# A change to a kernel

A Trainium2 kernel in raw Bass. Each change is traced through the code before it is run; then its result is given, and at the end why.

## The inputs

From the reference program:

~~~python
kernel_name = 'mk_macaron_d1_jaxref_r2_a7ff87'
~~~

The reference program's inputs, by name, type and shape:

~~~text
L0_attn_x: float32 [1, 4096, 1024]
L0_attn_W_in: float32 [2048, 1024]
L0_attn_conv_w: float32 [1024, 4]
L0_attn_conv_b: float32 [1024]
L0_attn_W_xproj: float32 [96, 1024]
L0_attn_W_dt: float32 [1024, 64]
L0_attn_b_dt: float32 [1024]
L0_attn_A_log: float32 [1024, 16]
L0_attn_Dskip: float32 [1024]
L0_attn_W_out: float32 [1024, 1024]
L0_ffn_weight: float32 [1024, 1024]
L0_ffn_bias: float32 [1024]
~~~

## The kernel

This version passes the check below. Parts that the changes do not touch are left out, as marked.

~~~python
from contextlib import ExitStack
import concourse.bass as bass
from concourse import mybir
ALU = mybir.AluOpType
ACT = mybir.ActivationFunctionType
AX_X = mybir.AxisListType.X
F32 = mybir.dt.float32
F16 = mybir.dt.float16
I32 = mybir.dt.int32
RADD = bass.bass_isa.ReduceOp.add
RABSMAX = bass.bass_isa.ReduceOp.absmax
P = 128
L, D = 4096, 1024
NS = 16
R = 64
G = D // P
HALF = 512
# ... lines 18 to 20 left out
T2 = 256
C2 = L // T2
TT2 = T2 // P
# ... lines 24 to 30 left out
def wait(eng, sem, count):
    if isinstance(count, int) and count <= 0:
        return
    eng.wait_ge(sem, count)
def wait_alone(eng, sem, count):
    if not isinstance(count, int):
        eng.wait_ge(sem, 1)
    wait(eng, sem, count)
def row_stats(dve, nc, row, stats, mv, vn, idle, chain, ready, read, k):
    for h in range(2):
        ins = nc.vector.bn_stats(stats[:, 6 * h:6 * h + 6], row[:, h * HALF:(h + 1) * HALF])
    ins.then_inc(chain, 1)
# ... lines 43 to 47 left out
    nc.vector.tensor_scalar(vn[:, 0:1], mv[:, 1:2], EPS, 1.0 / (XS * XS), ALU.add, ALU.mult)
    nc.vector.tensor_scalar(vn[:, 1:2], mv[:, 0:1], -1.0, None, ALU.mult).then_inc(ready, 1)
def row_scale(pool, nc, vn, minus_half, sn, ready, chain, done, used, k):
# ... lines 51 to 54 left out
    nc.gpsimd.tensor_tensor(sn[:, 1:2], vn[:, 1:2], sn[:, 0:1], ALU.mult).then_inc(done, 1)
def first_pass(nc, sem, ins, tern, wu_all, consts, ident, split_dram, dram):
    with ExitStack() as ctx:
        def sb(name, shape, dt=F32):
            return ctx.enter_context(nc.sbuf_tensor(name, shape, dt))
        wx = sb("wx", [P, G, R + 2 * NS])
        wdt = sb("wdt", [R, D])
        half_bias = sb("half_bias", [P, D])
# ... lines 63 to 71 left out
        xz = [sb(f"xz{i}", [P, 2, 2, G, T2], F16) for i in range(2)]
# ... lines 73 to 85 left out
        dtu = [late2[:, (2 + i) * T1:(3 + i) * T1] for i in range(2)]
# ... lines 87 to 100 left out
        minus_half = consts["minus_half"]
# ... lines 102 to 107 left out
        const_loaded, const_done = sem("const_loaded1"), sem("const_done1")
# ... lines 109 to 111 left out
        w_loaded = [sem(f"w_loaded{i}") for i in range(3)]
# ... lines 113 to 140 left out
        def last(k):
            return isinstance(k, int) and k + 1 >= L // P
# ... lines 143 to 152 left out
        def had_u(i, j):
            before = i if j else i - 1
            return not isinstance(i, int) or 0 <= before < C1
        ITEMS, PER_STEP = 24, 3
        def w_items(i, j):
            if not isinstance(i, int) or i > 0:
                return []
            first = ((i + 1) * TT1 + j) * PER_STEP
            return [(t, t // 8, t % 4, t % 8 >= 4) for t in range(first, first + PER_STEP)]
# ... lines 162 to 180 left out
        with nc.Block() as block:
            @block.sync
            def _(sp):
                loads = [(wx[:], ins["W_xproj"].rearrange("(g p) m -> p g m", p=P)), (wdt[:], ins["W_dt"]),
                         (half_bias[:], ins["bias"].partition_broadcast(P)),
                         (conv_w[:], ins["conv_w"].rearrange("(g p) k -> p g k", p=P)),
                         (conv_b[:], ins["conv_b"].rearrange("(g p) -> p g", p=P)),
                         (dt_b[:], ins["b_dt"].rearrange("(g p) -> p g", p=P)),
                         (dskip[:], ins["Dskip"].rearrange("(g p) -> p g", p=P))]
                def load_x(k, b, row):
                    wait_alone(sp, xn_done[0], k - 1)
                    wait_alone(sp, xb_done, k - 1)
                    sp.dma_start(xin[b][:], ins["x"][bass.ds(row, P), :]).then_inc(x_loaded[b], 16)
                sources = [ins["W_in"].rearrange("(k p) m -> p k m", p=P)[:, :, 0:D],
                           ins["W_in"].rearrange("(k p) m -> p k m", p=P)[:, :, D:2 * D],
                           ins["W_out"].rearrange("(k p) m -> p k m", p=P)]
                def load_w(t):
                    if t < ITEMS:
                        wait(sp, w_item_done, t - 2)
                        sp.dma_start(w_stage[t % 3].rearrange("p (k m) -> p k m", k=2),
                                     sources[t // 8][:, 2 * (t % 4):2 * (t % 4) + 2, :]).then_inc(w_loaded[t % 3], 16)
                def store_w(t, m, q):
                    wait(sp, w_item_done, t + 1)
                    sp.dma_start(split_dram[m - 1].rearrange("p (a k m) -> p a k m", a=2, k=G)[:, :, 2 * q:2 * q + 2, :],
                                 w_parts[t % 2]).then_inc(parts_stored[t % 2], 16)
                load_x(0, 0, 0)
                for i in range(2):
                    sp.dma_start(ffn_stage[:, i * 4 * D:(i + 1) * 4 * D].rearrange("p (k m) -> p k m", k=4),
                                 ins["W_ffn"].rearrange("(k p) m -> p k m", p=P)[:, 4 * i:4 * i + 4, :]
                                 ).then_inc(ffn_loaded[i], 16)
                with nc.allow_non_contiguous_dma(reason="small constants"):
                    for dst, src in loads:
                        sp.dma_start(dst, src).then_inc(const_loaded, 16)
                load_x(1, 1, P)
                for t in range(PER_STEP):
                    load_w(t)
                def s_stores(d, j, phase):
                    for v, kind, g in s_units(j, phase, "xcy") + s_units_before(j, phase):
                        if kind == "x":
                            wait_alone(sp, s_free[v % 2], d * NU + v // 2 + 1)
                            sp.dma_start(dram["b"][bass.ds(d * 2, 2)].rearrange("h n t -> n h t"),
                                         xdbl[R:R + NS, :].rearrange("n (h t) -> n h t", h=2)).then_inc(b_stored, 16)
                        if kind == "c":
                            wait_alone(sp, s_free[v % 2], d * NU + v // 2 + 1)
                            with nc.allow_non_contiguous_dma(reason="64 bytes a token"):
                                sp.dma_start(dram["ct"][bass.ds(d * T1, T1), :].rearrange("(t p) n -> p t n", p=P),
                                             ct[:]).then_inc(ct_stored, 16)
                        if kind == "y" and g % 2:
                            wait_alone(sp, s_free[v % 2], d * NU + v // 2 + 1)
                            sp.dma_start(dram["y0"][bass.ds(d * T1, T1), (g - 1) * P:(g + 1) * P].rearrange(
                                "(t p) n -> p t n", p=P), y0[g // 2 % 2]).then_inc(y0_stored[g // 2 % 2], 16)
                        if kind == "d":
                            wait_alone(sp, dt_done, d * G + g + 1)
                            wait_alone(sp, dtu_done, d * G + g + 1)
                            for name, tile in (("dt", dt), ("dtu", dtu)):
                                sp.dma_start(dram[name][bass.ds(d * 2, 2), :, g].rearrange("h p t -> p h t"),
                                             tile[g % 2][:].rearrange("p (h t) -> p h t", h=2)
                                             ).then_inc(dt_stored[g % 2], 16)
                def step(i, par, j, f_on, u_on, s_on):
# ... lines 240 to 243 left out
                    for t, m, q, split in w_items(i, j):
                        if split and m:
                            store_w(t, m, q)
                        load_w(t + PER_STEP)
                    if f_on:
                        wait_alone(sp, x1_done, k * 2 + 2)
                        sp.dma_start(dram["x1"][bass.ds(k * P, P), :], x1[j % 2][:]).then_inc(x1_stored[j % 2], 16)
# ... lines 251 to 255 left out
                    if f_on and j == TT1 - 1:
                        for b in range(2):
                            wait_alone(sp, tr_split[b], k * 2 + 2)
                        for a in range(2):
                            sp.dma_start(dram["xz"][bass.ds(f * 2, 2), a].rearrange("h p n -> p h n"),
# ... lines 261 to 272 left out
            def _(pool):
                def prologue():
                    nc.gpsimd.memset(consts["one"], 1.0)
# ... lines 276 to 286 left out
                def s_work(d, dpar, j, phase):
                    for v, kind, g in s_units_before(j, phase):
# ... lines 289 to 291 left out
                        nc.gpsimd.tensor_tensor(dtu[g % 2], dt[g % 2][:], u[dpar][:, g, :], ALU.mult).then_inc(dtu_done, 1)
                def step(i, par, j, f_on, u_on, s_on):
                    k = (i + 1) * TT1 + j
                    if f_on:
# ... lines 296 to 298 left out
                        if isinstance(k, int) and k == 0:
                            pool.wait_ge(const_done, 1)
                        nc.gpsimd.tensor_tensor(x1[j % 2][:], xin[j % 2][:], half_bias[:], ALU.add).then_inc(xb_done, 1)
# ... lines 302 to 318 left out
            def _(act):
                def normalise(n, src, k):
                    wait(act, scale_ready[n], k + 1)
                    wait(act, tr_full[1], k * 2 - 1 + n)
                    nc.scalar.activation(xn[n][:], src, ACT.Identity, bias=sn[n][:, 1:2],
                                         scale=sn[n][:, 0:1]).then_inc(xn_done[n], 1)
                def high(n, k, dst, b):
                    wait(act, tr_full[b], k * 2 + n + 1)
                    nc.scalar.activation(dst, p_tr[b][:].rearrange("p (g t) -> p g t", g=4), ACT.Copy).then_inc(hi_done[b], 1)
                def u_work(i, g):
# ... lines 329 to 331 left out
                    nc.scalar.activation(up[g % 2][:, 3:3 + T1], p_u[g % 2][:], ACT.Copy,
                                         scale=consts["u_scale"]).then_inc(up_done, 1)
# ... lines 334 to 340 left out
                def s_work(d, j, phase):
                    for v, kind, g in s_units(j, phase, "xd"):
# ... lines 343 to 348 left out
                        if kind == "d":
# ... lines 350 to 352 left out
                            nc.scalar.activation(rel[g % 2], p_s[v % 2][:], ACT.Relu, bias=dt_b[:, g:g + 1])
                            nc.scalar.activation(ex[g % 2], p_s[v % 2][:], ACT.Abs, bias=dt_b[:, g:g + 1]
                                                 ).then_inc(s_free[v % 2], 1)
                            wait(act, s_free[v % 2], d * NU + v // 2 + 1)
                            nc.scalar.activation(ex[g % 2], ex[g % 2], ACT.Exp, scale=-1.0).then_inc(exp_done, 1)
                            wait(act, exp_done, q + 1)
                            nc.scalar.activation(lg[g % 2], ex[g % 2], ACT.Ln, bias=1.0).then_inc(ln_done, 1)
                def prologue():
                    normalise(0, xin[0][:], 0)
                    act.wait_ge(const_loaded, 16 * 7)
                    nc.scalar.mul(half_bias[:], half_bias[:], 0.5).then_inc(const_done, 1)
                    for h in range(2):
                        act.wait_ge(tern_step, 3 + h)
                        nc.scalar.activation(tern[:, 4 * h:4 * h + 4, :].rearrange("p k m -> p (k m)"),
                                             ffn_stage[:, h * 4 * D:(h + 1) * 4 * D], ACT.Copy, bias=-ROUND
                                             ).then_inc(tern_done, 1)
                def w_high(i, j):
                    for t, m, q, split in w_items(i, j):
                        if split:
                            act.wait_ge(factor_done, m + 1)
                            act.wait_ge(w_loaded[t % 3], (t // 3 + 1) * 16)
# ... lines 374 to 416 left out
            def _(dve):
                def low(n, k, src_hi, dst, b):
                    wait(dve, hi_done[b], k * 2 + n + 1)
                    nc.vector.tensor_tensor(dst, p_tr[b][:].rearrange("p (g t) -> p g t", g=4), src_hi,
                                            ALU.subtract).then_inc(tr_split[b], 1)
                def conv(i, g):
                    q = i * G + g
                    src, dst = up[g % 2], acc[g % 2]
                    nc.vector.tensor_copy(src[:, 0:3], halo[:, g, :]).then_inc(conv_chain, 1)
# ... lines 426 to 428 left out
                    nc.vector.tensor_scalar(dst[:], src[:, 0:T1], conv_w[:, g, 0:1], conv_b[:, g:g + 1],
                                            ALU.mult, ALU.add).then_inc(conv_chain, 1)
                    for tap in (1, 2):
                        wait(dve, conv_chain, q * 4 + 1 + tap)
                        nc.vector.scalar_tensor_tensor(out=dst[:], in0=src[:, tap:tap + T1], scalar=conv_w[:, g, tap:tap + 1],
                                                       in1=dst[:], op0=ALU.mult, op1=ALU.add).then_inc(conv_chain, 1)
                    nc.vector.tensor_copy(halo[:, g, :], src[:, T1:T1 + 3])
                    wait(dve, conv_chain, q * 4 + 4)
                    nc.vector.scalar_tensor_tensor(out=dst[:], in0=src[:, 3:3 + T1], scalar=conv_w[:, g, 3:4],
                                                   in1=dst[:], op0=ALU.mult, op1=ALU.add).then_inc(conv_done, 1)
                def s_work(d, dpar, j, phase):
                    for v, kind, g in s_units(j, phase, "cy") + s_units_before(j, phase):
# ... lines 441 to 453 left out
                        if kind == "d":
                            wait(dve, dt_done, q)
                            wait(dve, exp_done, q + 1)
                            nc.vector.tensor_scalar(res[:], ex[g % 2], 1.0, -1.0, ALU.add, ALU.add).then_inc(sp_chain, 1)
# ... lines 458 to 461 left out
                            nc.vector.tensor_tensor(res[:], lg[g % 2], res[:], ALU.add).then_inc(sp_chain, 1)
# ... lines 463 to 465 left out
                            nc.vector.tensor_tensor(dt[g % 2][:], res[:], rel[g % 2], ALU.add).then_inc(dt_done, 1)
                def times_dskip(d, dpar, g):
# ... lines 468 to 470 left out
                    nc.vector.tensor_scalar(ud[g % 2][:], u[dpar][:, g, :], dskip[:, g:g + 1], None,
                                            ALU.mult).then_inc(ud_done, 1)
                steps = [0]
                def link(ins_):
                    steps[0] += 1
                    ins_.then_inc(w_small, 1)
# ... lines 477 to 480 left out
                def prologue():
# ... lines 482 to 484 left out
                    for h in range(2):
                        dve.wait_ge(ffn_loaded[h], 16)
                        ins_ = nc.vector.tensor_reduce(part[:, 3, h:h + 1], ffn_stage[:, h * 4 * D:(h + 1) * 4 * D], AX_X,
                                                       ALU.add, apply_absolute_value=True)
                    link(ins_)
                    over_quarters(3, 2, ALU.add)
                    dve.wait_ge(whole_done, 1)
                    link(nc.vector.tensor_scalar(tmp[:, 3, 0:1], whole[:, 3, 1:2], 1.0 / (D * D), None, ALU.mult))
                    link(nc.vector.tensor_scalar(tmp[:, 3, 1:2], tmp[:, 3, 0:1], EPS_FFN, None, ALU.add))
                    link(nc.vector.reciprocal(tmp[:, 3, 2:3], tmp[:, 3, 1:2]))
                    nc.vector.tensor_scalar(consts["ffn_scale"], tmp[:, 3, 0:1], 0.5 / XS, None, ALU.mult)
                    for h in range(2):
                        w = ffn_stage[:, h * 4 * D:(h + 1) * 4 * D]
                        nc.vector.tensor_scalar(w, w, tmp[:, 3, 2:3], -1.0, ALU.mult, ALU.max).then_inc(tern_step, 1)
                    for h in range(2):
                        w = ffn_stage[:, h * 4 * D:(h + 1) * 4 * D]
                        dve.wait_ge(tern_step, 1 + h)
                        nc.vector.tensor_scalar(w, w, 1.0, ROUND, ALU.min, ALU.add).then_inc(tern_step, 1)
                    dve.wait_ge(const_loaded, 16 * 7)
                def factor(m):
# ... lines 505 to 509 left out
                    if m == 0:
                        link(nc.vector.tensor_scalar(consts["u_scale"], tmp[:, 0, 1:2], 1.0 / (WS * XS), None, ALU.mult))
                    if m == 1:
                        link(nc.vector.tensor_scalar(consts["half_z"], tmp[:, 1, 1:2], 0.5 / (WS * XS), None, ALU.mult))
                    if m == 2:
                        link(nc.vector.tensor_scalar(consts["out_scale"], tmp[:, 2, 1:2], consts["half_z"], 1.0 / WS,
                                                     ALU.mult, ALU.mult))
                    nc.vector.tensor_scalar(tmp[:, m, 2:3], tmp[:, m, 3:4], WS, None, ALU.mult).then_inc(factor_done, 1)
                    dve.wait_ge(factor_done, m + 1)
                def w_work(i, j):
                    for t, m, q, split in w_items(i, j):
                        if not split:
                            dve.wait_ge(w_loaded[t % 3], (t // 3 + 1) * 16)
# ... lines 523 to 527 left out
                        else:
                            if q == 0:
                                factor(m)
                            hi, lo = ((w_parts[t % 2][:, a] if m else wu[a][:, 2 * q:2 * q + 2, :]) for a in range(2))
                            dve.wait_ge(w_hi_done, m * 4 + q + 1)
                            nc.vector.scalar_tensor_tensor(out=lo, in0=w_stage[t % 3].rearrange("p (k m) -> p k m", k=2),
                                                           scalar=tmp[:, m, 2:3], in1=hi,
                                                           op0=ALU.mult, op1=ALU.subtract).then_inc(w_item_done, 1)
                def step(i, par, j, f_on, u_on, s_on):
# ... lines 537 to 552 left out
                    if f_on:
                        wait(dve, xb_done, k + 1)
                        for h in range(2):
                            wait(dve, ffn_full, k * 2 + h + 1)
                            nc.vector.scalar_tensor_tensor(out=x1[j % 2][:, h * HALF:(h + 1) * HALF], in0=p_ffn[h][:],
                                                           scalar=consts["ffn_scale"],
                                                           in1=x1[j % 2][:, h * HALF:(h + 1) * HALF],
                                                           op0=ALU.mult, op1=ALU.add).then_inc(x1_done, 1)
# ... lines 561 to 578 left out
            def _(pe):
# ... lines 580 to 587 left out
                def ffn(k):
                    wait(pe, x1_done, k * 2)
                    for h in range(2):
                        for g in range(G):
                            if h == 0 and g % 4 == 0:
                                if isinstance(k, int) and k == 0:
# ... lines 594 to 609 left out
                def s_work(d, dpar, j, phase):
                    for v, kind, g in s_units(j, phase):
                        wait(pe, s_free[v % 2], d * NU + v // 2)
                        ps = p_s[v % 2]
                        if kind == "x":
                            if isinstance(d, int) and d == 0:
                                pe.wait_ge(const_loaded, 16 * 7)
# ... lines 617 to 636 left out
                def step(i, par, j, f_on, u_on, s_on):
# ... lines 638 to 648 left out
                    if u_on:
                        if j == 0:
                            for b in range(2):
                                wait(pe, tr_split[b], (i * TT1 + TT1) * 2)
                            if isinstance(i, int) and i == 0:
# ... lines 654 to 657 left out
                    if s_on:
                        s_work(i - 1, 1 - par, j, 3)
                    if u_on:
                        u_product(i, par, 2 * j + 1)
                drive(pe, step, prologue)
def second_pass(nc, sem, ins, tern, consts, ident, split_dram, dram, out):
    with ExitStack() as ctx:
        def sb(name, shape, dt=F32):
            return ctx.enter_context(nc.sbuf_tensor(name, shape, dt))
        wz = sb("wz", [P, 2, G, D], F16)
        wo = sb("wo", [P, 2, G, D], F16)
# ... lines 669 to 680 stand in the diff
        x1 = [sb(f"x1_2{t}", [P, D]) for t in range(TT2)]
        q = [sb(f"q{i}", [P, HALF]) for i in range(2 * TT2)]
        tokt = sb("tokt", [P, 2, G, P], F16)
        xn = sb("xn_2", [P, D])
        o = [sb(f"o{i}", [P, HALF]) for i in range(2)]
        small = sb("small2", [P, 48])
        stats, mv, vn, sn = small[:, 0:12], small[:, 12:14], small[:, 14:16], small[:, 16:18]
        gs = [small[:, 20 + 8 * t:28 + 8 * t] for t in range(TT2)]
        def banks(name, n, shape=(P, HALF)):
            return [ctx.enter_context(nc.psum_tensor(f"{name}{i}", list(shape), F32)) for i in range(n)]
        p_da = banks("p_da", 2)
# ... lines 692 to 698 stand in the diff
        xz_loaded = sem("xz2_loaded")
        x1_loaded = [sem(f"x1_2_loaded{t}") for t in range(TT2)]
        da_done, dbu_done, scan_done, carry_done = (sem(n) for n in ("da_done", "dbu_done", "scan_done", "carry_done"))
        ht_full = [sem(f"ht_full{t}") for t in range(TT2)]
        y_added = [sem(f"y_added{t}") for t in range(TT2)]
        g_full = [sem(f"g_full{i}") for i in range(2)]
        g_free = [sem(f"g_free{i}") for i in range(2)]
        th_done, gate_done = sem("th_done"), sem("gate_done")
        tok_chain, tok_scale, y_scaled, hi_done = (sem(n) for n in ("tok_chain", "tok_scale", "y_scaled", "hi2_done"))
        ln_chain, stats_ready, pow_done, scale_ready, xn_done = (
            sem(n) for n in ("ln2_chain", "stats2_ready", "pow2_done", "scale2_ready", "xn2_done"))
# ... lines 710 to 716 left out
        def flags(i):
            if isinstance(i, int):
                return 2 <= i, 1 <= i <= C2, i < C2
            return True, True, True
        def sequence(i):
            return [(n, *unit) for n in range(NS) for on, table in zip(flags(i), (FFN, OUT, ZED)) if on
                    for unit in table.get(n, [])]
        def base(i):
            if isinstance(i, int) and i < 2:
                return i * 2
            if isinstance(i, int) and i == C2 + 1:
                return base(C2) + 8
            return (i - 2) * 10 + 11
        def place(i, kind, t, x):
            at = [u[1:] for u in sequence(i)].index((kind, t, x))
# ... lines 732 to 737 stand in the diff
            body(1, 1)
            with eng.Fori(0, (C2 - 4) // 2) as turn:
                body(turn * 2 + 2, 0)
                body(turn * 2 + 3, 1)
            for i in range(C2 - 2, C2 + 2):
                body(i, i % 2)
        with nc.Block() as block:
            @block.sync
# ... lines 746 to 752 stand in the diff
                                     ).then_inc(dt_loaded[par], 16)
                    with nc.allow_non_contiguous_dma(reason="64 bytes a token"):
                        sp.dma_start(ct[par][:], dram["ct"][bass.ds(c * T2, T2), :].rearrange("(t p) n -> p t n", p=P)
                                     ).then_inc(dt_loaded[par], 16)
                def load_y(c, par):
                    if not (isinstance(c, int) and c < 2):
                        b, m = place(c - 1, "t", 1, 1)
                        wait_alone(sp, g_full[b], m + 1)
# ... lines 761 to 767 stand in the diff
                                 .to_broadcast([P, NB * T2])).then_inc(b_loaded[s], 16)
                def load_xz(c):
                    if not (isinstance(c, int) and c == 0):
                        b, m = place(c - 1, "z", 1, 1)
                        wait_alone(sp, g_full[b], m + 1)
                    for a in range(2):
                        sp.dma_start(xz[:, a].rearrange("p k t -> p (k t)"),
                                     dram["xz"][bass.ds(c, 1), a].rearrange("c p n -> p (c n)")).then_inc(xz_loaded, 16)
# ... lines 776 to 792 stand in the diff
                def body(i, par):
                    e_on, c_on, z_on = flags(i)
                    for n in range(NS):
                        if z_on and n % NB == 0:
                            if n + NB < NS:
# ... lines 798 to 805 stand in the diff
                            load_x1(i - 1, n // 5)
                        if c_on and n == 15:
                            store(i - 1, 0, 0)
                        if z_on and more(i) and n == 9:
                            load_y(i + 1, 1 - par)
                        if z_on and more(i) and n == 11:
                            load_xz(i + 1)
                drive(sp, body, prologue)
                for x in range(2):
# ... lines 815 to 835 stand in the diff
                    for x in range(2):
                        b, m = place(c, "z", t, x)
                        wait(pool, g_free[b], m + 1)
                        half = y[cpar][t][:, x * HALF:(x + 1) * HALF]
                        nc.gpsimd.tensor_tensor(half, q[2 * t + x][:], half, ALU.mult).then_inc(gate_done, 1)
                def add_bias(c, t):
                    wait(pool, xn_done, c * TT2 + t + 1)
                    nc.gpsimd.tensor_tensor(x1[t][:], x1[t][:], half_bias[:], ALU.add).then_inc(xb_done, 1)
                def finish(i, c, t, x):
                    b, m = place(i, "f", t, x)
                    wait(pool, g_free[b], m + 1)
                    wait(pool, xb_done, c * TT2 + t + 1)
                    nc.gpsimd.tensor_tensor(o[x][:], o[x][:], x1[t][:, x * HALF:(x + 1) * HALF], ALU.add).then_inc(fin_done, 1)
                def body(i, par):
                    e_on, c_on, z_on = flags(i)
# ... lines 851 to 860 stand in the diff
                            if n == 1:
                                finish(i - 1, i - 2, 0, 1)
                            if n in (4, 5):
                                finish(i, i - 2, 1, n - 4)
                        if c_on:
                            if n in (2, 3):
                                gate(i - 1, 1 - par, n - 2)
                            if n in (9, 14):
                                row_scale(pool, nc, vn, consts["minus_half"], sn, stats_ready, pow_done, scale_ready,
                                          xn_done, (i - 1) * TT2 + n // 14)
                            if n == 11:
                                if isinstance(i, int) and i == 1:
                                    pool.wait_ge(bias_done, 1)
                                add_bias(i - 1, 0)
                            if n == 15:
                                finish(i, i - 1, 0, 0)
                drive(pool, body, prologue)
# ... lines 878 to 889 stand in the diff
                    for p in pairs:
# ... lines 891 to 897 stand in the diff
                    b, m = place(i, "z", t, x)
                    wait(act, g_full[b], m + 1)
                    wait(act, gate_done, (i - 1) * 4 + 2 * t + 2)
                    nc.scalar.activation(q[2 * t + x][:], p_g[b][:], ACT.Tanh, scale=consts["half_z"]).then_inc(th_done, 1)
                def high(i, kind, t):
                    for x in range(2):
                        b, m = place(i, kind, t, x)
                        wait(act, g_full[b], m + 1)
                        nc.scalar.activation(tokt[:, 0, 4 * x:4 * x + 4, :], p_g[b][:].rearrange("p (g t) -> p g t", g=4),
                                             ACT.Copy).then_inc(hi_done, 1)
                def scale_y(c, cpar, t):
                    wait(act, tok_scale, c * TT2 + t + 1)
                    nc.scalar.activation(y[cpar][t][:], y[cpar][t][:], ACT.Copy, scale=gs[t][:, 3:4]).then_inc(y_scaled, 1)
                def ffn_out(i, c, t, x):
# ... lines 912 to 914 left out
                    nc.scalar.activation(o[x][:], p_g[b][:], ACT.Copy, scale=consts["ffn_scale"]).then_inc(g_free[b], 1)
                def normalise(i, c, t):
                    wait(act, scale_ready, c * TT2 + t + 1)
                    if not (isinstance(i, int) and i == 1 and t == 0):
                        b, m = place(i if t else i - 1, "n", 1 - t, 1)
                        wait(act, g_full[b], m + 1)
                    nc.scalar.activation(xn[:], x1[t][:], ACT.Identity, bias=sn[:, 1:2], scale=sn[:, 0:1]).then_inc(xn_done, 1)
                def body(i, par):
                    e_on, c_on, z_on = flags(i)
                    c = i - 1
                    for n in range(NS):
                        if z_on:
                            decays(i, par, n, (0, 1))
                        if e_on and n in (1, 2):
                            ffn_out(i, i - 2, 1, n - 1)
                        if c_on and n in (14, 15):
                            ffn_out(i, c, 0, n - 14)
                        if z_on and n in (3, 4, 9, 10):
# ... lines 933 to 938 stand in the diff
                            if n in (4, 7):
                                high(i, "t", n // 7)
                            if n == 9:
                                normalise(i, c, 0)
                            if n in (12, 15):
                                high(i, "n", n // 15)
                            if n == 14:
                                normalise(i, c, 1)
                drive(act, body, prologue)
# ... lines 948 to 966 stand in the diff
                            wait(dve, y_loaded[par], (c - par) * 16 + 32)
                        else:
                            wait(dve, y_added[t], c * NS + n)
                        wait(dve, ht_full[t], c * NS + n + 1)
                        nc.vector.scalar_tensor_tensor(out=y[par][t][:], in0=p_ht[t][:], scalar=ct[par][:, t, n:n + 1],
                                                       in1=y[par][t][:], op0=ALU.mult, op1=ALU.add).then_inc(y_added[t], 1)
                def silu_part(i, t, x):
                    b, m = place(i, "z", t, x)
                    wait(dve, th_done, i * 4 + 2 * t + x + 1)
                    nc.vector.scalar_tensor_tensor(out=q[2 * t + x][:], in0=q[2 * t + x][:], scalar=1.0, in1=p_g[b][:],
                                                   op0=ALU.add, op1=ALU.mult).then_inc(g_free[b], 1)
# ... lines 978 to 984 left out
                def add_product(i, t, x):
# ... lines 986 to 990 left out
                    half = x1[t][:, x * HALF:(x + 1) * HALF]
                    nc.vector.scalar_tensor_tensor(out=half, in0=p_g[b][:], scalar=gs[t][:, 4:5], in1=half,
                                                   op0=ALU.mult, op1=ALU.add).then_inc(g_free[b], 1)
                def token_scale(c, cpar, t):
                    k = (c * TT2 + t) * 4
                    wait(dve, gate_done, c * 4 + 2 * t + 2)
                    nc.vector.tensor_reduce(gs[t][:, 0:1], y[cpar][t][:], AX_X, ALU.max,
# ... lines 998 to 1005 left out
                    nc.vector.tensor_scalar(gs[t][:, 4:5], gs[t][:, 1:2], consts["out_scale"], 1.0 / WS, ALU.mult, ALU.mult)
                    wait(dve, tok_chain, k + 4)
                    nc.vector.tensor_scalar(gs[t][:, 3:4], gs[t][:, 2:3], WS, None, ALU.mult).then_inc(tok_scale, 1)
                def body(i, par):
                    e_on, c_on, z_on = flags(i)
                    for n in range(NS):
                        if c_on and n in (6, 7, 11, 12):
                            add_product(i, n // 11, (n - 6) if n < 8 else n - 11)
                        if z_on:
# ... lines 1015 to 1018 left out
                        if n and z_on:
# ... lines 1020 to 1038 left out
            def _(pe):
                def turn_state(c, n):
                    wait(pe, scan_done, c * (NS * 4) + n * 4 + 4)
# ... lines 1042 to 1046 left out
                def unit(i, par, kind, t, x):
# ... lines 1048 to 1051 left out
                    if kind in "tn":
                        if kind == "t":
                            src = y[1 - par][t]
                            wait(pe, y_scaled, (i - 1) * TT2 + t + 1)
                        else:
                            src = xn
                            wait(pe, xn_done, (i - 1) * TT2 + t + 1)
                        for k in range(4):
                            g = 4 * x + k
                            mm = nc.tensor.transpose(p_g[b][:, k * P:(k + 1) * P], src[:, g * P:(g + 1) * P], ident[:])
                    if kind == "f":
                        for a in range(2):
                            wait_evac(i - t, "n", t, a)
                        for g in range(G):
                            for a in range(2):
                                mm = nc.tensor.matmul(p_g[b][:], tokt[:, a, g, :], tern[:, g, cols],
                                                      start=(n == 0), stop=(n == 2 * G - 1))
                                n += 1
# ... lines 1070 to 1075 stand in the diff
                                                      start=(n == 0), stop=(n == 3 * G - 1))
                                n += 1
# ... lines 1078 to 1084 stand in the diff
                                                      start=(n == 0), stop=(n == 3 * G - 1))
                                n += 1
                    mm.then_inc(g_full[b], 1)
                def wait_evac(i, kind, t, a):
                    b, m = place(i, kind, t, a)
                    wait(pe, g_free[b], m + 1)
                def body(i, par):
                    e_on, c_on, z_on = flags(i)
                    seq = sequence(i)
                    for n in range(NS):
                        if n and z_on:
                            turn_state(i, n - 1)
# ... lines 1097 to 1102 left out
def macaron_block(nc, ins, out):
    dram = {
        "x1": nc.dram_tensor("x1_scratch", [L, D], F32, kind="Internal").ap(),
        "xz": nc.dram_tensor("xz_scratch", [C2, 2, P, G * T2], F16, kind="Internal").ap(),
        "y0": nc.dram_tensor("y0_scratch", [L, D], F32, kind="Internal").ap(),
        "dt": nc.dram_tensor("dt_scratch", [C2, P, G, T2], F32, kind="Internal").ap(),
        "dtu": nc.dram_tensor("dtu_scratch", [C2, P, G, T2], F32, kind="Internal").ap(),
        "b": nc.dram_tensor("b_scratch", [C2, NS, T2], F32, kind="Internal").ap(),
        "ct": nc.dram_tensor("ct_scratch", [L, NS], F32, kind="Internal").ap(),
    }
    split = [nc.dram_tensor(f"{n}_split", [P, 2 * G * D], F16, kind="Internal").ap() for n in ("wz", "wo")]
    with ExitStack() as ctx:
        def sem(name):
            return ctx.enter_context(nc.semaphore(name))
        tern = ctx.enter_context(nc.sbuf_tensor("tern", [P, G, D], F16))
        ident = ctx.enter_context(nc.sbuf_tensor("ident", [P, P], F32))
        c = ctx.enter_context(nc.sbuf_tensor("consts", [P, 8], F32))
        consts = {n: c[:, k:k + 1] for k, n in enumerate(("ffn_scale", "u_scale", "half_z", "out_scale", "minus_half", "one"))}
        with nc.sbuf_tensor("wu", [P, 2, G, D], F16) as wu_t:
            first_pass(nc, sem, ins, tern, wu_t[:], consts, ident, split, dram)
        second_pass(nc, sem, ins, tern, consts, ident, split, dram, out)
def kernel(L0_attn_x, L0_attn_W_in, L0_attn_conv_w, L0_attn_conv_b, L0_attn_W_xproj, L0_attn_W_dt, L0_attn_b_dt,
# ... lines 1125 to 1128 left out
    arrays = {"x": L0_attn_x.reshape(L, D), "W_ffn": L0_ffn_weight.T, "bias": L0_ffn_bias, "W_in": L0_attn_W_in.T,
# ... lines 1130 to 1134 left out
    ins = {n: nc.dram_tensor("in_" + n, list(a.shape), mybir.dt.from_np(a.dtype), kind="ExternalInput").ap()
           for n, a in arrays.items()}
    out = nc.dram_tensor("out", [L, D], F32, kind="ExternalOutput").ap()
    macaron_block(nc, ins, out)
    r = run_bass_kernel_spmd(nc, [{"in_" + n: a for n, a in arrays.items()}], core_ids=[0])
    return r.results[0]["out"].reshape(1, L, D)
~~~

## The check

Each version is built for the chip and then run in the instruction-level simulator with its race detector on. The run must end, and the outputs must be finite and agree with the reference within bounds. A version can fail by a data race, a semaphore race, a deadlock, NaN or inf, wrong values, a read of memory that it has not written, or a refusal by the build. The simulator fills memory that was never written with NaN and refuses most reads of bytes that still belong to an earlier tile. The race detector takes semaphore waits and drains, with what follows from them, as order. Queue order serves between TensorE's matmuls and transposes, except in the row-tile case below; on another engine it does not order a compute instruction's write after an earlier compute instruction's read, whatever the distance. It also counts as data races, when nothing orders them, two engines on one PSUM bank and 32-partition quadrant, reads included; two matmuls from different row tiles of one tiling mode into one bank and quadrant; and two Pool instructions in which different Q7 cores both read or both write the same 16 partitions, the cores being counted from each operand's start partition. A wait on an engine's compute instruction covers its earlier compute instructions. Most reads of SBUF or PSUM bytes last written under another tensor's name are refused, padding included.

## Change 1, to the kernel above

~~~diff
--- before.py
+++ after.py
@@ -669,12 +669,14 @@
         half_bias = sb("half_bias2", [P, D])
         neg_a = sb("neg_a", [P, G, NS])
         carry = sb("carry", [P, NS, G])
+        edge_dt = sb("edge_dt", [P, 1, G // 2])
+        factor = [sb(f"carry_factor{i}", [P, NS, G]) for i in range(2)]
         dt = [sb(f"dt_{i}", [P, G, T2]) for i in range(2)]
         dtu = [sb(f"dtu_{i}", [P, G, T2]) for i in range(2)]
         ct = [sb(f"ct_{i}", [P, TT2, NS]) for i in range(2)]
         NB = 2
         bb = [sb(f"bb{i}", [P, NB, T2]) for i in range(2)]
-        dbu = [sb(f"dbu{i}", [P, G // 2, T2]) for i in range(4)]
+        dbu = [sb(f"dbu{i}", [P, G, T2]) for i in range(2)]
         h = [sb(f"h{i}", [P, G, T2]) for i in range(2)]
         y = [[sb(f"y{i}{t}", [P, D]) for t in range(TT2)] for i in range(2)]
         xz = sb("xz_2", [P, 2, G, T2], F16)
@@ -692,7 +694,9 @@
         p_ht = banks("p_ht", TT2, (P, D))
         p_g = banks("p_g", 2)
         const_loaded, w_loaded, a_done, bias_done = (sem(n) for n in ("const_loaded2", "w2_loaded", "a_done", "bias2_done"))
-        carry_set = sem("carry_set")
+        carry_set, da_zeroed, product_done = sem("carry_set"), sem("da_zeroed"), sem("product_done")
+        edge_loaded, edge_arg, edge_done = sem("edge_loaded"), sem("edge_arg"), sem("edge_done")
+        bias_loaded = sem("bias2_loaded")
         dt_loaded = [sem(f"dt2_loaded{i}") for i in range(2)]
         y_loaded = [sem(f"y2_loaded{i}") for i in range(2)]
         b_loaded = [sem(f"b2_loaded{i}") for i in range(2)]
@@ -732,6 +736,10 @@
             return at % 2, base(i) + at // 2
         def more(i):
             return not (isinstance(i, int) and i >= C2 - 1)
+        def odd(ap):
+            return ap.rearrange("p n (q two) -> p n q two", two=2)[:, :, :, 1]
+        def edge(i):
+            return not (isinstance(i, int) and i + 2 >= C2)
         def drive(eng, body, prologue):
             prologue()
             body(0, 0)
@@ -746,7 +754,7 @@
             def _(sp):
                 def load_scan(c, par):
                     wait_alone(sp, da_done, (c - 1) * NS * 4)
-                    wait_alone(sp, dbu_done, (c - 1) * NS * 2)
+                    wait_alone(sp, dbu_done, (c - 1) * NS)
                     wait_alone(sp, y_added[1], (c - 1) * NS)
                     for name, tile in (("dt", dt), ("dtu", dtu)):
                         sp.dma_start(tile[par][:], dram[name][bass.ds(c, 1)].rearrange("c p g t -> p (c g) t")
@@ -761,7 +769,7 @@
                     for t in range(TT2):
                         sp.dma_start(y[par][t][:], dram["y0"][bass.ds(c * T2 + t * P, P), :]).then_inc(y_loaded[par], 16)
                 def load_b(c, n):
-                    wait_alone(sp, dbu_done, (c * NS + n - NB) * 2)
+                    wait_alone(sp, dbu_done, c * NS + n - NB)
                     s = n // NB % 2
                     sp.dma_start(bb[s][:].rearrange("p n t -> p (n t)"),
                                  dram["b"].rearrange("c n t -> c (n t)")[bass.ds(c, 1), n * T2:(n + NB) * T2]
@@ -776,17 +784,22 @@
                 def load_x1(c, t):
                     wait_alone(sp, fin_done, ((c - 1) * TT2 + t + 1) * 2)
                     sp.dma_start(x1[t][:], dram["x1"][bass.ds(c * T2 + t * P, P), :]).then_inc(x1_loaded[t], 16)
+                def load_edge(c):
+                    wait_alone(sp, edge_arg, c - 1)
+                    with nc.allow_non_contiguous_dma(reason="a column"):
+                        sp.dma_start(edge_dt[:, 0, :], dram["dt"][bass.ds(c, 1)].rearrange(
+                            "c p (q two) t -> p (c q) two t", two=2)[:, :, 1, 0]).then_inc(edge_loaded, 16)
+                def load_w(k):
+                    sp.dma_start((wz, wo)[k][:].rearrange("p a k m -> p (a k m)"), split_dram[k]).then_inc(w_loaded, 16)
                 def prologue():
                     with nc.allow_non_contiguous_dma(reason="constants"):
                         sp.dma_start(neg_a[:], ins["A_log"].rearrange("(g p) n -> p g n", p=P)).then_inc(const_loaded, 16)
-                    sp.dma_start(half_bias[:], ins["bias"].partition_broadcast(P)).then_inc(const_loaded, 16)
                     load_scan(0, 0)
                     load_b(0, 0)
+                    load_edge(1)
                     load_y(0, 0)
+                    sp.dma_start(half_bias[:], ins["bias"].partition_broadcast(P)).then_inc(bias_loaded, 16)
                     load_xz(0)
-                    for dst, src in ((wz, split_dram[0]), (wo, split_dram[1])):
-                        sp.dma_start(dst[:].rearrange("p a k m -> p (a k m)"), src).then_inc(w_loaded, 16)
-                    load_scan(1, 1)
                 def store(c, t, x):
                     wait_alone(sp, fin_done, (c * TT2 + t) * 2 + x + 1)
                     sp.dma_start(out[bass.ds(c * T2 + t * P, P), x * HALF:(x + 1) * HALF], o[x][:]).then_inc(o_stored[x], 16)
@@ -798,8 +811,12 @@
                                 load_b(i, n + NB)
                             elif more(i):
                                 load_b(i + 1, 0)
-                        if z_on and more(i) and n == 2 and not (isinstance(i, int) and i == 0):
+                        if isinstance(i, int) and i == 0 and n in (0, 5):
+                            load_w(n // 5)
+                        if z_on and more(i) and n == 2:
                             load_scan(i + 1, 1 - par)
+                        if z_on and edge(i) and n == 6:
+                            load_edge(i + 2)
                         if e_on and n in (1, 4, 5):
                             store(i - 2, *{1: (0, 1), 4: (1, 0), 5: (1, 1)}[n])
                         if c_on and n in (1, 5):
@@ -815,21 +832,39 @@
                     sp.wait_ge(o_stored[x], 16 * C2 * TT2)
             @block.gpsimd
             def _(pool):
+                def edge_argument(c, par):
+                    wait(pool, edge_loaded, c * 16)
+                    nc.gpsimd.tensor_tensor(odd(factor[par][:]), edge_dt[:].to_broadcast([P, NS, G // 2]),
+                                            neg_a[:].rearrange("p (q two) n -> p n q two", two=2)[:, :, :, 1],
+                                            ALU.mult).then_inc(edge_arg, 1)
                 def prologue():
                     nc.gpsimd.memset(carry[:], 0.0).then_inc(carry_set, 1)
+                    for f in factor:
+                        nc.gpsimd.memset(f[:], 1.0).then_inc(carry_set, 1)
+                    pool.wait_ge(a_done, 2)
+                    pool.wait_ge(carry_set, 3)
+                    edge_argument(1, 1)
                 def times_b(i, par, n):
                     if n == 0:
                         wait(pool, dt_loaded[par], (i - par) * 24 + 48)
                     if n % NB == 0:
                         wait(pool, b_loaded[n // NB % 2], (i * (NS // NB // 2) + n // NB // 2 + 1) * 16)
+                    state = dbu[n % 2]
                     for f in range(2):
                         wait(pool, scan_done, i * (NS * 4) + (n - 2) * 4 + 2 * f + 2)
-                        nc.gpsimd.tensor_tensor(dbu[n % 2 * 2 + f][:], dtu[par][:, 4 * f:4 * f + 4, :],
+                        nc.gpsimd.tensor_tensor(state[:, 4 * f:4 * f + 4, :], dtu[par][:, 4 * f:4 * f + 4, :],
                                                 bb[n // NB % 2][:, n % NB:n % NB + 1, :].to_broadcast([P, G // 2, T2]),
-                                                ALU.mult).then_inc(dbu_done, 1)
-                def keep(c, n):
+                                                ALU.mult).then_inc(product_done, 1)
+                    wait(pool, product_done, (i * NS + n + 1) * 2)
+                    wait(pool, carry_done, (i - 1) * NS + n + 1)
+                    first = state[:].rearrange("p (q two) t -> p q two t", two=2)[:, :, 1, 0]
+                    nc.gpsimd.tensor_tensor(first, first, carry[:, n, :].rearrange("p (q two) -> p q two", two=2)[:, :, 1],
+                                            ALU.add).then_inc(dbu_done, 1)
+                def keep(c, cpar, n):
                     wait(pool, scan_done, c * (NS * 4) + n * 4 + 4)
-                    nc.gpsimd.tensor_tensor(carry[:, n, :], h[n % 2][:, :, T2 - 1], consts["one"].to_broadcast([P, G]),
+                    if n == 0 and not (isinstance(c, int) and c == C2 - 1):
+                        wait(pool, edge_done, c + 1)
+                    nc.gpsimd.tensor_tensor(carry[:, n, :], h[n % 2][:, :, T2 - 1], factor[1 - cpar][:, n, :],
                                             ALU.mult).then_inc(carry_done, 1)
                 def gate(c, cpar, t):
                     wait(pool, y_added[t], c * NS + NS)
@@ -851,10 +886,12 @@
                     for n in range(NS):
                         if z_on:
                             if n >= 2:
-                                keep(i, n - 2)
+                                keep(i, par, n - 2)
                             elif c_on:
-                                keep(i - 1, NS - 2 + n)
+                                keep(i - 1, 1 - par, NS - 2 + n)
                             times_b(i, par, n)
+                            if edge(i) and n == 8:
+                                edge_argument(i + 2, par)
                         if e_on:
                             if n == 0:
                                 add_bias(i - 2, 1)
@@ -878,12 +915,16 @@
             @block.scalar
             def _(act):
                 def prologue():
-                    act.wait_ge(const_loaded, 32)
+                    act.wait_ge(const_loaded, 16)
                     nc.scalar.activation(neg_a[:], neg_a[:], ACT.Exp).then_inc(a_done, 1)
                     act.wait_ge(a_done, 1)
                     nc.scalar.mul(neg_a[:], neg_a[:], -1.0).then_inc(a_done, 1)
-                    nc.scalar.mul(half_bias[:], half_bias[:], 0.5).then_inc(bias_done, 1)
                     act.wait_ge(a_done, 2)
+                    act.wait_ge(da_zeroed, 2)
+                    edge_decays(0, 1, 1)
+                def edge_decays(m, par, count):
+                    wait(act, edge_arg, m + count)
+                    nc.scalar.activation(odd(factor[par][:]), odd(factor[par][:]), ACT.Exp).then_inc(edge_done, 1)
                 def decays(i, par, n, pairs):
                     if n == 0 and pairs[0] == 0:
                         wait(act, dt_loaded[par], (i - par) * 24 + 48)
@@ -891,7 +932,7 @@
                         wait(act, scan_done, i * (NS * 4) + n * 4 + p - 1)
                         for k in range(2):
                             g = 2 * p + k
-                            ins_ = nc.scalar.activation(p_da[p % 2][:, k * T2:(k + 1) * T2], dt[par][:, g, :], ACT.Exp,
+                            ins_ = nc.scalar.activation(p_da[p % 2][:, k * T2 + k:(k + 1) * T2], dt[par][:, g, k:], ACT.Exp,
                                                         scale=neg_a[:, g, n:n + 1])
                         ins_.then_inc(da_done, 1)
                 def tanh(i, t, x):
@@ -933,6 +974,11 @@
                             tanh(i, n // 9, n - 3 if n < 9 else n - 9)
                         if z_on:
                             decays(i, par, n, (2, 3))
+                            if edge(i) and n == 10:
+                                edge_decays(i, par, 2)
+                            if isinstance(i, int) and i == 0 and n == 0:
+                                act.wait_ge(bias_loaded, 16)
+                                nc.scalar.mul(half_bias[:], half_bias[:], 0.5).then_inc(bias_done, 1)
                         if c_on:
                             if n in (3, 4):
                                 scale_y(c, 1 - par, n - 3)
@@ -948,19 +994,19 @@
             @block.vector
             def _(dve):
                 def prologue():
-                    dve.wait_ge(carry_set, 1)
+                    for b in range(2):
+                        nc.vector.memset(p_da[b][:, T2:T2 + 1], 0.0).then_inc(da_zeroed, 1)
+                    dve.wait_ge(carry_set, 3)
+                    dve.wait_ge(da_zeroed, 2)
                 def scans(i, n, half):
-                    for g in range(4 * half, 4 * half + 4):
-                        if g % 2 == 0:
-                            wait(dve, da_done, i * (NS * 4) + n * 4 + g // 2 + 1)
-                        if g % 4 == 0:
-                            wait(dve, dbu_done, i * (NS * 2) + n * 2 + g // 4 + 1)
-                        if g == 0:
-                            wait(dve, carry_done, i * NS + n - 1)
-                        ins_ = nc.vector.tensor_tensor_scan(h[n % 2][:, g, :], p_da[g // 2 % 2][:, (g % 2) * T2:(g % 2 + 1) * T2],
-                                                            dbu[n % 2 * 2 + g // 4][:, g % 4, :], carry[:, n, g:g + 1], ALU.mult, ALU.add)
-                        if g % 2:
-                            ins_.then_inc(scan_done, 1)
+                    if half == 0:
+                        wait(dve, dbu_done, i * NS + n + 1)
+                        wait(dve, carry_done, i * NS + n - 1)
+                    for p in range(2 * half, 2 * half + 2):
+                        wait(dve, da_done, i * (NS * 4) + n * 4 + p + 1)
+                        nc.vector.tensor_tensor_scan(h[n % 2][:, 2 * p:2 * p + 2, :].rearrange("p g t -> p (g t)"), p_da[p % 2][:],
+                                                     dbu[n % 2][:, 2 * p:2 * p + 2, :].rearrange("p g t -> p (g t)"),
+                                                     carry[:, n, 2 * p:2 * p + 1], ALU.mult, ALU.add).then_inc(scan_done, 1)
                 def add_state(c, par, n):
                     for t in range(TT2):
                         if n == 0:
@@ -1070,6 +1116,8 @@
                     if kind == "o":
                         for a in range(2):
                             wait_evac(i, "t", t, a)
+                        if isinstance(i, int) and i == 1:
+                            pe.wait_ge(w_loaded, 32)
                         for g in range(G):
                             for ta, wa in ((0, 0), (0, 1), (1, 0)):
                                 mm = nc.tensor.matmul(p_g[b][:], tokt[:, ta, g, :], wo[:, wa, g, cols],
@@ -1078,7 +1126,7 @@
                     if kind == "z":
                         wait(pe, xz_loaded, i * 32 + 32)
                         if isinstance(i, int) and i == 0:
-                            pe.wait_ge(w_loaded, 32)
+                            pe.wait_ge(w_loaded, 16)
                         for g in range(G):
                             for xa, wa in ((0, 0), (0, 1), (1, 0)):
                                 mm = nc.tensor.matmul(p_g[b][:], xz[:, xa, g, t * P:(t + 1) * P], wz[:, wa, g, cols],
~~~

### Trace

1. The hunks in order.
 - Buffers: `edge_dt` and two `factor` tiles are new. `dbu` becomes two [P,8,256] tiles.
 - Semaphores: `da_zeroed`, `product_done`, `edge_loaded`, `edge_arg`, `edge_done` and `bias_loaded` are new.
 - Helpers `odd` and `edge` are added, and `dbu_done` falls from 2 to 1 per state.
 - SP: `load_edge` and `load_w` are added. The weight loads move to body 0, n=0 and n=5, and `load_scan(1,1)` moves to n=2.
 - Pool: factor memsets, `edge_argument`, a carry add in `times_b`, and a factor in `keep`.
 - ACT: `edge_decays`, decays that skip column 256, and the bias multiply moved.
 - DVE: `p_da` column 256 is zeroed, and one scan covers each pair of groups.
 - PE: z waits `w_loaded` 16 and o waits 32.

2. Space in bytes per partition:
 - wz and wo 65536, tern 16384, ident 512, consts 32, half_bias 4096, neg_a and carry 1024, edge_dt 16, factor 1024;
 - dt and dtu 32768, ct 256, bb 4096, dbu, h and y 49152;
 - xz, x1 and q 24576, tokt, xn and o 12288, small 192.
 The sum is 211952. The Trainium skill's SBUF page leaves 224 − 16, about 208 KiB (about 212,800 bytes), so it fits with about 900 spare.

3. Does the joined scan keep its meaning? Decays write columns 0..255 for k=0 and 257..511 for k=1 from `dt[par][:, g, k:]`, 255 elements. Column 256 holds 0, so the odd group starts at its first `dbu` value. That value must include exp(dt0·A)·h_last. `keep(c)` multiplies by `factor[1 - cpar]`, the tile of chunk c+1. Its even columns stay 1.0 and its odd ones are the exponential. Even groups still take raw carry as initial. The values agree.

4. Who writes column 256 before the first scan? The two DVE memsets do, and `dve.wait_ge(da_zeroed, 2)` follows. ACT also waits for 2 before its first bank write. The output is fp32, legal in PSUM. Later, ACT for pair p waits `scan_done` at p−1, so the scan of p−2 has left that bank.

5. Edge counts.
 - Prologue: `load_edge(1)` brings 16, `edge_argument(1,1)` waits 16 and gives `edge_arg` 1, and `edge_decays(0,1,1)` gives `edge_done` 1. `keep(0,·,0)` waits for 1.
 - Body 2: `load_edge(4)` waits `edge_arg` 3, the argument waits 64, ACT waits 4, and `edge_done` becomes 4. `keep(3)` waits 4.
 - Last: i=13 loads chunk 15. i=14 loads none, and `keep(14)` waits 15, which is reached. `keep(15)` reads an already ordered factor and its result is unused.
 Each `edge_loaded` DMA follows the Pool's use of the previous one, so those increments are ordered.

6. Can `edge_argument(i+2, par)` overwrite `factor[par]` while `keep(i-1, ·, 15)` reads it? Both are Pool instructions, and queue order is not enough. Before n=8 ends, `wait(pool, product_done, (i * NS + n + 1) * 2)` waits on a product issued after that keep, which covers it. ACT's previous write of the tile is ordered by the `edge_done` wait in `keep(i-1, ·, 0)`.

7. `dbu` and carry. `times_b(i,n)` waits `scan_done` for n−2 by halves, +2 and +4, matching pairs 0-1 and 2-3. The in-place add waits both products and `carry_done` (i−1)·16+n+1, which is `keep(i-1,n)`. `keep(i,n)` overwrites carry after the scans of n, and those scans waited `dbu_done`, so the add's read is finished. For i=0 the carry count is at most 0, and `carry_set` 3 covers the memset.

8. Operands. `edge_dt` [P,1,4] broadcasts to [P,16,4] and the strided `neg_a` view is [P,16,4]. Partitions stay in dim 0 and GpSimd touches no PSUM. The scan has one PSUM input and one SBUF input, 512 columns each.

9. Moved loads. `load_scan(1,1)` has zero counts and an unused slot. `load_b(c,n)` waits `dbu_done` c·16+n−2, so states through n−3 have finished with that `bb` slot. `const_loaded` now has one DMA and a wait of 16. The bias has its own semaphore, and `bias_done` reaches Pool before body 1's add.

10. Is `w_loaded` 16 proof that wz arrived? `load_w(0)` and `load_w(1)` both do `.then_inc(w_loaded, 16)`. Formerly PE waited 32, the sum of both. Now z waits 16 in body 0. The Trainium skill's DMA page says a DMA posts its 16 in pieces from up to 16 engines, and that two DMAs in flight on one semaphore can fill a count between them. The question is whether `load_w(1)` is issued only after the wait is met.

11. SP between them in body 0: n=2 `load_b(0,4)` waits `dbu_done` 2, `load_scan(1,1)` waits nothing, n=4 `load_b(0,6)` waits 4. No line waits on `w_loaded` or `g_full`. `dbu_done` 4 needs `times_b(0,3)`, hence `scan_done` 8, hence scans (0,1). Those need `dbu_done` 2 and `da_done` 8. ACT reaches its first `tanh`, the first ACT user of z, only at n=3, after decays (0,1).

12. Could DVE bring PE into that chain? `add_state(0,·,0)` waits `ht_full`. It would help only if it stood before the second half of scans (0,1) and a z unit stood before turn_state(0,0) on PE. Both the ZED table and that DVE body are left out. The printed waits give no such order, and turn_state(0,0) comes at PE's n=1 before that n's units.

13. On the printed lines the second weight DMA may run while the first is unfinished, so z's wait of 16 can be met by a mixture of both. The matching data hazard is PE reading wz early, but the wait itself is faulty first. The wait of 32 for wo is sound.

14. Forecast: scan algebra, edge parity and space hold. The exposed point is the shared `w_loaded` with a partial wait, which should be reported as a semaphore race. The doubt is a possible ordering through the left-out PE and DVE lines.

Verdict before the run: it fails with a semaphore race (chance of passing: 40 in 100).

### Result

The version failed with a semaphore race.

~~~text
SemaphoreRace: SP (I-9106) increments semaphore 166:w2_loaded from 16 to 32 and is not ordered after PE (I-15596)'s wait for it >= 16, which can be met by SP (I-9098) (incremented it to 16) and also by this update: on hardware the wait may pass after either.
~~~

## Trying a fix

Steps 10 to 13 found this fault: I-9098 and I-9106 are `load_w(0)` and `load_w(1)`, and PE's I-15596 is z's wait for 16 on `w2_loaded`. A repair must give wo its own semaphore; z's wait then counts wz alone.

~~~diff
--- before.py
+++ after.py
@@ -697,5 +697,5 @@
         carry_set, da_zeroed, product_done = sem("carry_set"), sem("da_zeroed"), sem("product_done")
         edge_loaded, edge_arg, edge_done = sem("edge_loaded"), sem("edge_arg"), sem("edge_done")
-        bias_loaded = sem("bias2_loaded")
+        bias_loaded, wo_loaded = sem("bias2_loaded"), sem("wo2_loaded")
         dt_loaded = [sem(f"dt2_loaded{i}") for i in range(2)]
         y_loaded = [sem(f"y2_loaded{i}") for i in range(2)]
@@ -791,5 +791,6 @@
                             "c p (q two) t -> p (c q) two t", two=2)[:, :, 1, 0]).then_inc(edge_loaded, 16)
                 def load_w(k):
-                    sp.dma_start((wz, wo)[k][:].rearrange("p a k m -> p (a k m)"), split_dram[k]).then_inc(w_loaded, 16)
+                    sp.dma_start((wz, wo)[k][:].rearrange("p a k m -> p (a k m)"), split_dram[k]
+                                 ).then_inc((w_loaded, wo_loaded)[k], 16)
                 def prologue():
                     with nc.allow_non_contiguous_dma(reason="constants"):
@@ -1118,5 +1119,5 @@
                             wait_evac(i, "t", t, a)
                         if isinstance(i, int) and i == 1:
-                            pe.wait_ge(w_loaded, 32)
+                            pe.wait_ge(wo_loaded, 16)
                         for g in range(G):
                             for ta, wa in ((0, 0), (0, 1), (1, 0)):
~~~

Each semaphore now receives exactly one DMA's 16, so z's wait proves wz and o's wait proves wo; no later increment can mix in. Both loads are issued in body 0, so neither wait lacks its count. SBUF is unchanged. One more semaphore is used, which likely fits. The remaining risk is a second fault in the edge, carry or scan code that the first one hid, though the counts retraced there hold. Chance of passing: 83 in 100.

The patched version passed the check.

The run confirms that with `wo_loaded` neither wait can be met by the other weight load, and that the added semaphore builds; the patched version was not run on a chip. The patch cures the fault and adds no order between the two loads, so the split weight loads and the joined scan stay. The pass covers the three hunks together and proves no single one. The "must" of the try was too strict: by the rule below, SP waiting for `w_loaded` 16 before it issues `load_w(1)` would also remove the race, but it would add an order between the two loads.

## Why change 1 failed

Where DMAs raise the semaphore, as here, a wait for at least a count is safe from an increment that it did not count only when that increment is ordered after the wait, or after the increments that the wait counted. The race message states the first half of this rule, and the SP waits of step 11 give neither order. Before the change PE waited for 32, the sum of both loads, which only both together reach.

A chip can be harmed. The Trainium skill's DMA page says that each engine posts its own part of the 16 and that two DMAs in flight on one semaphore can fill a count early, with stale data seen on trn2. PE could then read wz incomplete. How often is not known.

The trace in hindsight. The forecast was right. Step 10 decided it by asking whether `load_w(1)` is issued only after z's wait is met, and step 11 showed that the SP waits before it do not depend on PE having passed that wait. Step 10's question was narrower than the rule, since an order after the arrival of `load_w(0)` would also have served. The space sum in step 2 recounts to 211952 bytes, about 900 below the limit of about 212,800. Step 12 rested on the left-out ZED table and DVE body and could only say that the printed waits give no order; the result settles that doubt, since the message finds none. The trace named no second fault, and the pass shows none: the patched version leaves the factor, edge and joined-scan code of steps 3 to 8 as it was.

To carry over. When a wait on a semaphore shared by several DMAs is lowered from their total to the share of one, check that the later DMA is issued only after that wait has passed or after the DMAs that the wait counts have completed, or that each DMA has its own semaphore.
